# A change to a kernel

A Trainium2 kernel in raw Bass. Each change is traced through the code before it is run; then its result is given, and at the end why.

## The inputs

From the reference program:

~~~python
kernel_name = 'mk_flamingo_gated_d2_seqx_r4_fdd3f1'
~~~

The reference program's inputs, by name, type and shape:

~~~text
x: float32 [32, 128, 256]
ctx_1024: float32 [32, 128, 256]
mask_BxS2_ik0: int32 [32, 128]
g_xattn: float32 [2]
g_ffn: float32 [2]
L0_xattn_Wq: float32 [256, 256]
L0_xattn_bq: float32 [256]
L0_xattn_Wk: float32 [256, 256]
L0_xattn_bk: float32 [256]
L0_xattn_Wv: float32 [256, 256]
L0_xattn_bv: float32 [256]
L0_xattn_Wo: float32 [256, 256]
L0_xattn_bo: float32 [256]
L0_ffn_Wr: float32 [256, 8]
L0_ffn_br: float32 [8]
L0_ffn_W_up: float32 [4, 256, 682]
L0_ffn_b_up: float32 [4, 682]
L0_ffn_W_down: float32 [8, 682, 256]
L0_ffn_b_down: float32 [8, 256]
L1_xattn_w_sim: float32 [768]
L1_xattn_b_sim: float32 [1]
L1_xattn_W_qv: float32 [1024, 256]
L1_xattn_b_qv: float32 [256]
L1_ffn_wg: float32 [256, 8]
L1_ffn_W: float32 [8, 256, 256]
L1_ffn_b: float32 [8, 256]
~~~

## The kernel

This version passes the check below. Parts that the changes do not touch are left out, as marked.

~~~python
import numpy as np
import concourse.bass as bass
from concourse import mybir
from contextlib import ExitStack
F32 = mybir.dt.float32
BF16 = mybir.dt.bfloat16
I32 = mybir.dt.int32
ALU = mybir.AluOpType
ACT = mybir.ActivationFunctionType
AX = mybir.AxisListType
REDUCE_MAX = bass.bass_isa.ReduceOp.max
P = 128
BATCHES, SEQ, D = 32, 128, 256
TOKENS = BATCHES * SEQ
QUAD = 4
QT = QUAD * P
QUADS = TOKENS // QT
HALVES = D // P
HEADS, HD = 16, 16
EXPERTS = 8
CAP = TOKENS // EXPERTS
# ... lines 22 to 39 left out
def setup(nc, S, T):
    with ExitStack() as ctx:
        sem = ctx.enter_context(Semaphores(nc)).new
# ... lines 43 to 80 left out
def project_qkv(nc, S, T):
    with ExitStack() as ctx:
        sb = lambda n, s, d=F32: ctx.enter_context(nc.sbuf_tensor(n, s, d))
        sem = ctx.enter_context(Semaphores(nc)).new
# ... lines 85 to 90 left out
        xn = [sb(f"xn{i}", [P, QUAD, D]) for i in range(2)]
# ... lines 92 to 275 left out
TILES = TOKENS // P
# ... lines 277 to 287 left out
    def exists(self):
        return not isinstance(self.base, int) or 0 <= self.base * 4 + self.k < TILES
    def tile(self):
        return self.base * 4 + self.k
def wait(engine, semaphore, value):
    if not isinstance(value, int) or value > 0:
        engine.wait_ge(semaphore, value)
# ... lines 295 to 302 left out
def attention(nc, S, T):
    with ExitStack() as ctx:
        sb = lambda n, s, d=F32: ctx.enter_context(nc.sbuf_tensor(n, s, d))
        sem = ctx.enter_context(Semaphores(nc)).new
# ... lines 307 to 327 left out
        xn = [sb(f"b_xn{i}", [P, D]) for i in range(2)]
# ... lines 329 to 381 left out
            def emit(s):
                if s.k % 2 == 0 and s.plus(2).exists():
                    load_stacks(s.plus(2))
                if s.plus(1).exists():
                    load_tiles(s.plus(1))
                if s.plus(-1).exists():
                    sp.wait_ge(x1_s, s.count(1, 0))
                    sp.dma_start(x1_t[:, bass.ds(s.plus(-1).tile(), 1), :].rearrange("p a d -> p (a d)"),
                                 x1[(s.k - 1) % 2][:]).then_inc(x1_out[(s.k - 1) % 2], 16)
                if s.plus(-2).exists():
                    sp.wait_ge(xn_s, s.count(1, -1))
                    sp.dma_start(xn_t[:, bass.ds(s.plus(-2).tile(), 1), 0:D].rearrange("p a d -> p (a d)"),
                                 xn[s.k % 2][:]).then_inc(xn_out[s.k % 2], 16)
# ... lines 395 to 418 left out
            def emit(s):
                if s.plus(1).exists():
                    widen(s.plus(1))
                if s.exists():
                    slot = s.k % 2
                    pool.wait_ge(x_in_s[slot], s.dma(2))
                    nc.gpsimd.tensor_tensor(x_res[slot][:], x_res[slot][:], bo[:], ALU.add).then_inc(xb_s, 1)
                if s.plus(-1).exists():
                    pool.wait_ge(mom_s, s.count(1, 0))
                    nc.gpsimd.tensor_tensor(vareps[:], moments[(s.k - 1) % 2][:, 1:2], S["eps"][:, 0:1], ALU.add).then_inc(ve_s, 1)
                    pool.wait_ge(ve_s, s.count(1, 0))
                    wait(pool, xn_s, s.count(1, -1))
                    nc.gpsimd.tensor_tensor(rstd[:], vareps[:], S["minus_half"][:, 0:1], ALU.pow).then_inc(rstd_s, 1)
# ... lines 432 to 434 left out
        def _(dve):
# ... lines 436 to 458 left out
            def residual(s):
# ... lines 460 to 464 left out
                nc.vector.scalar_tensor_tensor(x1[slot][:], ps_o, S["tanh_g"][:, 0:1], x_res[slot][:],
                                               ALU.mult, ALU.add).then_inc(x1_s, 1)
# ... lines 467 to 470 left out
            def norm(s):
                slot = s.k % 2
                dve.wait_ge(rstd_s, s.count(1, 1))
                wait(dve, xnT_ps, s.count(1, -1))
                if s.plus(-2).exists():
                    dve.wait_ge(xn_out[slot], s.plus(-2).dma(2))
                nc.vector.tensor_scalar(xn[slot][:], x1[slot][:], moments[slot][:, 0:1], rstd[:],
                                        ALU.subtract, ALU.mult).then_inc(xn_s, 1)
            def emit(s):
                if s.plus(1).exists():
                    row_max(s.plus(1), 0)
                    row_max(s.plus(1), 1)
                if s.plus(-2).exists():
                    norm(s.plus(-2))
                if s.plus(1).exists():
                    row_max(s.plus(1), 2)
                    row_max(s.plus(1), 3)
                    split_max(s.plus(1))
                if s.plus(-1).exists():
                    normalise(s.plus(-1))
                    residual(s.plus(-1))
                if s.plus(1).exists():
                    max_out(s.plus(1))
# ... lines 494 to 501 left out
        def _(act):
            act.wait_ge(w_s, 64)
            def emit(s):
                if s.plus(-1).exists():
                    act.wait_ge(ctx_ps, s.count(1, 0))
                    wait(act, ctxT_ps, s.count(1, -1))
                    nc.scalar.activation(ctxT[:], ps_ctx[:], ACT.Copy).then_inc(ctxT_s, 1)
                if s.exists():
                    for g in range(4):
                        act.wait_ge(st_ps, s.count(4, g + 1))
                        if g < 2:
                            wait(act, ctx_ps, s.count(1, 0))
                        else:
                            act.wait_ge(av_s, s.count(3, g - 1))
                        nc.scalar.activation(probs[g % 2][:], ps_st[g % 2][:].rearrange("p (h q) -> p h q", h=4),
                                             ACT.Exp, scale=1.0 / HD ** 0.5).then_inc(exp_s, 1)
                if s.plus(-2).exists():
                    act.wait_ge(xnT_ps, s.count(1, -1))
                    wait(act, lg_ps, s.count(1, -2))
                    nc.scalar.activation(xnT[:], ps_xnT.rearrange("p (h t) -> p h t", h=HALVES), ACT.Copy).then_inc(xnT_s, 1)
                if s.plus(-1).exists():
                    act.wait_ge(aT_ps, s.count(1, 0))
                    wait(act, o_ps, s.count(1, -1))
                    nc.scalar.activation(attnT[:], ps_aT.rearrange("p (h t) -> p h t", h=HALVES), ACT.Copy).then_inc(aT_s, 1)
                if s.plus(-2).exists():
                    act.wait_ge(lg_ps, s.count(1, -1))
                    nc.scalar.activation(S["logitsT"][:, bass.ds(s.plus(-2).tile() * P, P)], ps_lg, ACT.Identity,
                                         bias=br[:]).then_inc(lg_s, 1)
            steps(act, emit, 2)
        @block.tensor
        def _(pe):
# ... lines 533 to 536 left out
            def scores(s, g):
# ... lines 538 to 540 left out
                wait(pe, max_s, s.count(4, g - 1))
# ... lines 542 to 545 left out
            def shifted(s, g):
                if g == 0:
                    pe.wait_ge(nmT_s, s.count(1, 1))
                wait(pe, exp_s, s.count(4, g - 1))
# ... lines 550 to 554 left out
            def context(s, g):
                pe.wait_ge(exp_s, s.count(4, g + 1))
                if g == 0:
                    pe.wait_ge(vw_s, s.count(1, 1))
                    wait(pe, ctxT_s, s.count(1, 0))
# ... lines 560 to 563 left out
            def emit(s):
# ... lines 565 to 580 left out
                if s.plus(-1).exists():
                    pe.wait_ge(ctxT_s, s.count(1, 0))
                    wait(pe, lg_s, s.count(1, -2))
# ... lines 584 to 586 left out
                if s.plus(-2).exists():
                    pe.wait_ge(xn_s, s.count(1, -1))
                    wait(pe, x1_s, s.count(1, -1))
# ... lines 590 to 594 left out
                if s.plus(-1).exists():
                    pe.wait_ge(attn_s, s.count(1, 0))
                    wait(pe, nmT_s, min_tile(s.count(1, 1)))
# ... lines 598 to 616 left out
            def max_T(s):
                pe.wait_ge(nm_s, s.count(1, 1))
                wait(pe, aT_s, s.count(1, -1))
# ... lines 620 to 631 left out
def route_top_k(nc, S, T):
    E, TT, N = EXPERTS, TOK_T, EXPERTS * TOK_T
    with ExitStack() as ctx:
        sb = lambda n, s, d=F32: ctx.enter_context(nc.sbuf_tensor(n, s, d))
        sem = ctx.enter_context(Semaphores(nc)).new
# ... lines 637 to 651 left out
        above, equal, chosen, early = (sb(n, [P, E, TT], BF16) for n in ("above", "equal", "chosen", "early"))
# ... lines 653 to 667 left out
        (lg_s, mx_s, sub_s, ex_s, sum_s, rec_s, sc_s, keyT_s, key_s, iota_s, tab_s, bit_s, thr0_s, cand_s, cnt_s, cntb_s, tot_s,
         step_s, thr_s, row_s, thrT_s, thrb_s, cmp_s, cnt1_s, red_s, scan_s, off_s, rank_s, early_s, mix_s, ch_s, cnt2_s, pos_s,
         posi_s, dg_s, dgb_s, hot_s, hotb_s, hotv_s, hott_s, idx_ps, idxf_s, idxi_s, out_s, in_s) = (
            sem("pc_" + n) for n in (
# ... lines 672 to 676 left out
        def _(sp):
# ... lines 678 to 681 left out
            sp.dma_start(T["idx"].rearrange("(e a b) -> a e b", e=E, a=32), idx_i[:]).then_inc(in_s, 16)
            sp.wait_ge(in_s, 16)
            sp.dma_start(S["idx"][:], T["idx"].rearrange("(e p c) -> p e c", e=E, p=P)).then_inc(in_s, 16)
            sp.wait_ge(in_s, 32)
        @block.gpsimd
        def _(pool):
# ... lines 688 to 701 left out
            for e in range(E):
# ... lines 703 to 705 left out
                nc.gpsimd.tensor_tensor(hot_v[e % 2][:, :, 1, :], hot_b[e % 2][:], tile_no[:], ALU.mult).then_inc(hott_s, 1)
        @block.scalar
        def _(act):
            act.wait_ge(sub_s, 1)
# ... lines 710 to 713 left out
        def _(dve):
# ... lines 715 to 729 left out
            V.tensor_tensor(ex[:], lg, tmax[:].unsqueeze(2).broadcast_to([P, TT, E]), ALU.subtract).then_inc(sub_s, 1)
            dve.wait_ge(ex_s, 1)
            V.tensor_reduce(tsum[:], ex[:], AX.X, ALU.add).then_inc(sum_s, 1)
# ... lines 733 to 735 left out
            V.tensor_tensor(score[:], ex[:], tsum[:].unsqueeze(2).broadcast_to([P, TT, E]), ALU.mult).then_inc(sc_s, 1)
            dve.wait_ge(key_s, 1)
            dve.wait_ge(bit_s, 8)
            with dve.Fori(0, KEY_BITS) as i:
# ... lines 740 to 747 left out
                V.tensor_scalar(step[:], ps_n[:, 0:1], CAP - 0.5, bit_f[:, bit], ALU.is_ge, ALU.mult).then_inc(step_s, 1)
# ... lines 749 to 758 left out
            def ranks(ps_c, done):
                tot = ps_c[:, N:]
                V.tensor_tensor_scan(scan[:].rearrange("p e t -> p (e t)"), S["keep"][:].rearrange("p e t -> p (e t)"), tot, 0.0,
                                     ALU.mult, ALU.add).then_inc(scan_s, 1)
# ... lines 763 to 765 left out
                V.tensor_tensor(rank[:], scan[:], ps_c[:, 0:N].rearrange("p (e t) -> p e t", e=E), ALU.add).then_inc(rank_s, 1)
# ... lines 767 to 769 left out
            V.tensor_reduce(n_above[:], ps_t[:, N:2 * N].rearrange("p (e t) -> p e t", e=E), AX.X, ALU.add).then_inc(red_s, 1)
            ranks(ps_c, 0)
            dve.wait_ge(red_s, 1)
            V.tensor_tensor(rank[:], rank[:], n_above[:].unsqueeze(2).broadcast_to([P, E, TT]), ALU.add).then_inc(early_s, 1)
            dve.wait_ge(early_s, 1)
            V.scalar_tensor_tensor(early[:].rearrange("p e t -> p (e t)"), rank[:].rearrange("p e t -> p (e t)"), CAP - 0.5,
                                   equal[:].rearrange("p e t -> p (e t)"), ALU.is_lt, ALU.mult).then_inc(mix_s, 1)
            dve.wait_ge(mix_s, 1)
            V.tensor_tensor(chosen[:], early[:], above[:], ALU.add).then_inc(ch_s, 1)
            dve.wait_ge(cnt2_s, 1)
            ranks(ps_i, 1)
            V.tensor_scalar(rank[:], rank[:], 2.0 * TOKENS, None, ALU.add).then_inc(pos_s, 1)
            dve.wait_ge(pos_s, 1)
            V.scalar_tensor_tensor(pos_i[:].rearrange("p e t -> p (e t)"), chosen[:].rearrange("p e t -> p (e t)"), -2.0 * TOKENS,
                                   rank[:].rearrange("p e t -> p (e t)"), ALU.mult, ALU.add).then_inc(posi_s, 1)
# ... lines 785 to 790 left out
            for e in range(E):
# ... lines 792 to 800 left out
                V.tensor_scalar(hot_v[par][:, :, 0, :], hot_b[par][:], part_no[:], None, ALU.mult).then_inc(hotv_s, 1)
# ... lines 802 to 804 left out
            V.scalar_tensor_tensor(idx_i[:], idx_f[:, :, 1, :], float(P), idx_f[:, :, 0, :], ALU.mult, ALU.add).then_inc(idxi_s, 1)
        @block.tensor
        def _(pe):
# ... lines 808 to 828 left out
            running_count(nc, flat(chosen), S["before"], S["ones_b"], ps_i).then_inc(cnt2_s, 1)
# ... lines 830 to 837 left out
def expert_choice_ffn(nc, S, T):
# ... lines 839 to 841 left out
    ST = CAP // P
    with ExitStack() as ctx:
        sb = lambda n, s, d=F32: ctx.enter_context(nc.sbuf_tensor(n, s, d))
        sem = ctx.enter_context(Semaphores(nc)).new
        ident = S["ident"]
        rows = [sb(f"rows{i}", [P, ST, ROW0]) for i in range(2)]
# ... lines 848 to 857 left out
        rows_in = [sem(f"pd_rows{i}") for i in range(2)]
        dn_in = [sem(f"pd_dn{i}") for i in range(2)]
        up_in = sem("pd_up")
        added = sem("pd_added")
        one_s, t_ps, gT_s, gate_s, u_ps, mid_s, y_ps, y_s, b_in = (sem("pd_" + n) for n in (
# ... lines 863 to 870 left out
        def _(sp):
            sp.wait_ge(one_s, 2)
            def emit(g, first, last):
                if not first:
                    sp.wait_ge(u_ps, g * 2 * MT)
                sp.dma_start(w_up[:], T["W_up"][bass.ds(g, 1)].rearrange("a (h p) f -> p (a h) f", p=P)).then_inc(up_in, 16)
                if not first:
                    sp.wait_ge(mid_s, g * 2 * MT)
                sp.dma_start(b_up[:, 0:MT - 1], T["b_up"][bass.ds(g, 1), 0:(MT - 1) * P].rearrange("a (m p) -> p (a m)", p=P),
                             allow_slow_non_contiguous=True).then_inc(b_in, 16)
                sp.dma_start(b_up[0:LAST, MT - 1:MT], T["b_up"][bass.ds(g, 1), (MT - 1) * P:].rearrange("a p -> p a"),
                             allow_slow_non_contiguous=True).then_inc(b_in, 16)
                for par in range(2):
                    if not first:
                        sp.wait_ge(y_ps, (g * 2 + (par - 1)) * (ST // 2))
                    e = bass.ds(g * 2 + par, 1)
                    sp.dma_start(w_dn[par][:, 0:MT - 1, :], T["W_down"][e, 0:(MT - 1) * P].rearrange("a (m p) d -> p (a m) d", p=P)
                                 ).then_inc(dn_in[par], 16)
                    sp.dma_start(w_dn[par][0:LAST, MT - 1, :], T["W_down"][e, (MT - 1) * P:].rearrange("a p d -> p (a d)")
                                 ).then_inc(dn_in[par], 16)
                    sp.dma_start(w_dn[par][LAST:LAST + 1, MT - 1, :], T["b_down"][e]).then_inc(dn_in[par], 16)
            groups(sp, emit)
        @block.gpsimd
        def _(pool):
            def gather(e, par, first):
# ... lines 896 to 898 left out
                for c in range(ST):
                    pool.indirect_dma_start(
                        out=rows[par][:, c, :], out_offset=None, in_=T["rows0"],
                        in_offset=bass.IndirectOffsetOnAxis(ap=S["idx"][:, e, c:c + 1], axis=0)).then_inc(rows_in[par], 16)
            def add(e, par):
                pool.wait_ge(y_s, (e + 1) * ST)
                if e:
                    pool.wait_ge(added, e * 16 * ST)
                for c in range(ST):
                    pool.indirect_dma_start(
                        out=T["resid"], out_offset=bass.IndirectOffsetOnAxis(ap=S["idx"][:, e, c:c + 1], axis=0),
                        in_=y[par][:, c, :], in_offset=None, compute_op=ALU.add).then_inc(added, 16)
            gather(0, 0, True)
            gather(1, 1, True)
            for e in range(EXPERTS):
                add(e, e % 2)
                if e + 2 < EXPERTS:
                    gather(e + 2, e % 2, False)
            pool.wait_ge(added, EXPERTS * 16 * ST)
        @block.vector
        def _(dve):
            for i in range(2):
                nc.vector.memset(mid[i][MT - 1][:], 1.0).then_inc(one_s, 1)
            def emit(g, first, last):
                for par in range(2):
                    e = g * 2 + par
                    dve.wait_ge(t_ps, e + 1)
                    if not first:
                        dve.wait_ge(u_ps, (e - 1) * MT)
                    nc.vector.tensor_copy(gT[par][:, 1, :], ps_t[1][:]).then_inc(gT_s, 1)
                    dve.wait_ge(rows_in[par], (g + 1) * 16 * ST)
                    nc.vector.tensor_scalar(gate[par][:], rows[par][:, :, bass.ds(g * 2 + (D + par), 1)].rearrange("p c a -> p (c a)"),
                                            S["tanh_g"][:, 2:3], None, ALU.mult).then_inc(gate_s, 1)
                    dve.wait_ge(gate_s, e + 1)
                    for c in range(ST):
                        if c % 2 == 0:
                            dve.wait_ge(y_ps, e * (ST // 2) + (c // 2 + 1))
                        if not first and c == 0:
                            dve.wait_ge(added, (e - 1) * 16 * ST)
                        nc.vector.tensor_scalar(y[par][:, c, :], ps_y[c // 2][:, c % 2 * D:(c % 2 + 1) * D], gate[par][:, c:c + 1],
                                                None, ALU.mult).then_inc(y_s, 1)
            groups(dve, emit)
        @block.scalar
        def _(act):
            act.wait_ge(one_s, 2)
            def emit(g, first, last):
                for par in range(2):
                    e = g * 2 + par
                    act.wait_ge(t_ps, e + 1)
                    if not first:
                        act.wait_ge(u_ps, (e - 1) * MT)
                    nc.scalar.activation(gT[par][:, 0, :], ps_t[0][:], ACT.Copy).then_inc(gT_s, 1)
                    act.wait_ge(b_in, (g + 1) * 32)
                    for m in range(MT):
                        n = P if m < MT - 1 else LAST
                        act.wait_ge(u_ps, e * MT + (m + 1))
                        if not first:
                            act.wait_ge(y_ps, (e - 1) * (ST // 2))
                        nc.scalar.activation(mid[par][m][0:n, :], ps_u[(par * MT + m) % 4][0:n, :], ACT.Silu,
                                             bias=b_up[0:n, m:m + 1]).then_inc(mid_s, 1)
            groups(act, emit)
        @block.tensor
        def _(pe):
            def turn(e, par, n16, first):
                pe.wait_ge(rows_in[par], n16)
                if not first:
                    pe.wait_ge(gT_s, e * 2)
                for h in range(HALVES):
                    for c in range(ST):
                        ins = nc.tensor.transpose(ps_t[h][:, c * P:(c + 1) * P], rows[par][:, c, h * P:(h + 1) * P], ident[:])
# ... lines 969 to 981 left out
            def down(g, e, par, first):
                pe.wait_ge(dn_in[par], (g + 1) * 48)
                pe.wait_ge(mid_s, (e + 1) * MT)
                for c in range(ST):
                    if c == 0 and not (first and par == 0):
                        pe.wait_ge(y_s, e * ST)
# ... lines 988 to 993 left out
            def emit(g, first, last):
                for par in range(2):
                    e = g * 2 + par
                    up(g, e, par, first)
                    if not (last and par == 1):
                        turn(e + 1, 1 - par, (g + (1 + par)) * 16 * ST, False)
                    down(g, e, par, first)
            turn(0, 0, 16 * ST, True)
            groups(pe, emit)
ROW1 = D + 4
DROPPED = 2 * TOKENS
def deep_steps(engine, emit, head, tail):
    for k in range(-head, 8):
        emit(Step(0, k))
    with engine.Fori(2, TILES // 4 - 1) as base:
# ... lines 1009 to 1012 left out
def bidirectional_attention(nc, S, T):
    E, HEAD, TAIL = EXPERTS, 3, 8
    with ExitStack() as ctx:
        sb = lambda n, s, d=F32: ctx.enter_context(nc.sbuf_tensor(n, s, d))
        four = lambda n, s, d=F32: [sb(f"{n}{i}", s, d) for i in range(4)]
        sem = ctx.enter_context(Semaphores(nc)).new
# ... lines 1019 to 1023 left out
        wg = sb("wg", [P, HALVES, EXPERTS])
# ... lines 1025 to 1038 left out
        row4 = four("d_row4", [P, D + 2])
        xn4, x4T = four("d_xn4", [P, D]), four("d_x4T", [P, HALVES, P])
        rows = sb("d_rows", [P, TILES, ROW1])
        lgT = sb("r_lgT", [EXPERTS, QUAD, P])
        prob, first = sb("r_prob", [P, QUAD, E]), sb("r_first", [P, QUAD, E])
        rev_i, rev = sb("r_rev_i", [P, QUAD, E], I32), sb("r_rev", [P, QUAD, E])
        base_i, base = sb("r_base_i", [P, QUAD, E], I32), sb("r_base", [P, QUAD, E])
        tok_i = sb("r_tok_i", [P, TILES], I32)
        tmax, tsum, inv_e, pmax, best = (sb("r_" + n, [P, QUAD]) for n in ("tmax", "tsum", "inv", "pmax", "best"))
        chosen = sb("r_chosen", [P, QUAD, E], BF16)
        seen = sb("r_seen", [P, E])
# ... lines 1050 to 1055 stand in the diff
        w_s, one_s, thb_s, tab_s = sem("pe_w"), sem("pe_one"), sem("pe_thb"), sem("pe_tab")
        x_in_s, c_in_s = [sem(f"pe_xin{i}") for i in range(4)], [sem(f"pe_cin{i}") for i in range(4)]
        (t_ps, enc_s, encT_s, cT_s, encW_s, sim_ps, max_s, exp_s, inv_s, an_s, a_ps, aT_s, hq_ps, hqT_s, ehqT_s, prod_s, s1_s, v_s,
         vmax_s, vsub_s, vexp_s, row_ps, invb_s, row_s, col_ps, col_s, wc_s, out_ps, x3_s, st_s, mom_s, ve_s, rstd_s, st4_s,
         mom4_s, ve4_s, rstd4_s, xn4_s, x4_ps, x4T_s, lg_ps, lg_s, xb_s, keep_s, stored_s) = (sem("pe_" + n) for n in (
# ... lines 1061 to 1068 stand in the diff
        out_t = T["out"].rearrange("(t p) d -> p t d", p=P)
        one = lambda ap: ap.rearrange("p a d -> p (a d)")
        def quad_of(s, k):
            return s.plus(-k)
        def at(u, per, extra):
            return u.base * per + (u.k // 4 * per + extra)
        @block.sync
        def _(sp):
            def load(s):
                slot4 = s.k % 4
                wait(sp, enc_s, s.count(1, -3))
                wait(sp, xb_s, s.count(1, -3))
                sp.dma_start(x_in[slot4][:], one(x_t[:, bass.ds(s.tile(), 1), :])).then_inc(x_in_s[slot4], 16)
                wait(sp, hq_ps, s.count(1, -3))
                sp.dma_start(c_in[slot4][:], one(c_t[:, bass.ds(s.tile(), 1), :])).then_inc(c_in_s[slot4], 16)
# ... lines 1084 to 1093 left out
            def emit(s):
                if s.exists() and s.plus(4).exists():
                    load(s.plus(4))
                u = quad_of(s, 7)
                if s.k % 4 == 3 and u.exists():
                    sp.wait_ge(keep_s, u.count(1, 4))
                    sp.dma_start(out_t[:, bass.ds(u.tile(), QUAD), :], rows[:, bass.ds(u.tile(), QUAD), 0:D]).then_inc(stored_s, 16)
# ... lines 1101 to 1103 left out
        def _(pool):
            G = nc.gpsimd
            for i in range(4):
                G.memset(enc[i][:, D:D + 1], 1.0).then_inc(one_s, 1)
            G.iota(rev_i[:], [[0, QUAD], [-1, E]], base=E, channel_multiplier=0).then_inc(tab_s, 1)
            G.iota(base_i[:], [[0, QUAD], [CAP, E]], base=-DROPPED, channel_multiplier=0).then_inc(tab_s, 1)
            G.iota(tok_i[:], [[-P, TILES]], base=TOKENS, channel_multiplier=-1).then_inc(tab_s, 1)
            def power(u, mom, mom_sem, ve, ve_sem, out, out_sem):
                pool.wait_ge(mom_sem, u.count(1, 1))
                G.tensor_tensor(ve[u.k % 4][:], mom[u.k % 4][:, 1:2], S["eps"][:, 0:1], ALU.add).then_inc(ve_sem, 1)
                pool.wait_ge(ve_sem, u.count(1, 1))
                G.tensor_tensor(out[u.k % 4], ve[u.k % 4][:], S["minus_half"][:, 0:1], ALU.pow).then_inc(out_sem, 1)
            rstd_out = [t[:] for t in rstd]
            rstd4_out = [t[:, D + 1:D + 2] for t in row4]
            def emit(s):
                slot4 = s.k % 4
                if s.exists():
                    pool.wait_ge(v_s, s.count(1, 1))
                    pool.wait_ge(x_in_s[slot4], s.dma(4))
                    wait(pool, x3_s, s.count(1, -3))
                    G.tensor_tensor(xb[slot4][:], x_in[slot4][:], b_qv[:], ALU.add).then_inc(xb_s, 1)
                    G.partition_all_reduce(v_max[slot4][:], v[slot4][:], P, REDUCE_MAX).then_inc(vmax_s, 1)
                u = s.plus(3)
                if u.exists():
                    power(u, moments, mom_s, vareps, ve_s, rstd_out, rstd_s)
                u = s.plus(2)
                if u.exists():
                    pool.wait_ge(enc_s, u.count(1, 1))
                    wait(pool, s1_s, u.count(1, -3))
                    G.tensor_tensor(prod[u.k % 4][:], enc[u.k % 4][:, 0:D], w1_row[:], ALU.mult).then_inc(prod_s, 1)
# ... lines 1134 to 1139 stand in the diff
                        pool.wait_ge(dest_s, at(u, 1, 1))
                        for j in (2 * k - 4, 2 * k - 3):
# ... lines 1142 to 1147 stand in the diff
            for tile in range(-HEAD, TILES + TAIL):
                emit(Step(0, tile))
            pool.wait_ge(sent_s, 16 * TILES)
        @block.vector
        def _(dve):
            V = nc.vector
            def statistics(u):
                i = u.k % 4
                dve.wait_ge(x_in_s[i], u.dma(4))
                V.bn_stats(stats[i][:], x_in[i][:]).then_inc(st_s, 1)
                settle(nc, S, dve, st_s, u.count(1, 1))
                V.bn_aggr(moments[i][:], stats[i][:]).then_inc(mom_s, 1)
            def normalise(u):
# ... lines 1161 to 1163 left out
                V.tensor_scalar(enc[i][:, 0:D], x_in[i][:], moments[i][:, 0:1], rstd[i][:],
                                ALU.subtract, ALU.mult).then_inc(enc_s, 1)
            def dot_w1(u):
                dve.wait_ge(prod_s, u.count(1, 1))
                V.tensor_reduce(s1[u.k % 4][:], prod[u.k % 4][:], AX.X, ALU.add).then_inc(s1_s, 1)
            def weigh(u):
                dve.wait_ge(encT_s, u.count(1, 1))
                for h in range(HALVES):
                    V.tensor_scalar(encW[u.k % 4][:, h, :], encT[u.k % 4][:, h, :], w_sim[:, 2, h:h + 1], w_sim[:, 1, h:h + 1],
                                    ALU.mult, ALU.add).then_inc(encW_s, 1)
            def row_max(u):
# ... lines 1175 to 1179 left out
                V.tensor_scalar(v[i][:], s1[i][:], b_sim[:], neg_max[i][:], ALU.add, ALU.subtract).then_inc(v_s, 1)
# ... lines 1181 to 1184 left out
            def context_row(u):
# ... lines 1186 to 1189 left out
                V.tensor_scalar(hc_row[i][:], ps_row[0:1, 0:D], inv_b[i][:], None, ALU.mult).then_inc(row_s, 1)
            def fold(u):
# ... lines 1192 to 1195 left out
                for h in range(HALVES):
                    V.scalar_tensor_tensor(w_c[i][:, h, :], w_f[:, 3, h, :], hc_col[i][:, h:h + 1], w_f[:, 0, h, :],
                                           ALU.mult, ALU.add).then_inc(wc_s, 1)
            def scale_a(u):
# ... lines 1200 to 1203 left out
                V.tensor_scalar(a_n[i][:], a_w[i][:], inv[i][:], None, ALU.mult).then_inc(an_s, 1)
            def product(u):
                i = u.k % 4
                dve.wait_ge(hqT_s, u.count(1, 1))
                V.tensor_tensor(ehqT[i][:], hqT[i][:], encT[i][:], ALU.mult).then_inc(ehqT_s, 1)
            def residual(u):
# ... lines 1210 to 1212 left out
                wait(dve, keep_s, u.count(1, -3))
                V.scalar_tensor_tensor(row4[i][:, 0:D], ps_out[:, 0:D], S["tanh_g"][:, 1:2], xb[i][:], ALU.mult, ALU.add).then_inc(x3_s, 1)
# ... lines 1215 to 1220 left out
            def normalise4(u):
# ... lines 1222 to 1225 left out
                V.tensor_scalar(xn4[i][:], row4[i][:, 0:D], moments4[i][:, 0:1], row4[i][:, D + 1:D + 2],
                                ALU.subtract, ALU.mult).then_inc(xn4_s, 1)
# ... lines 1228 to 1231 left out
            def link(u, i, ins):
                ins.then_inc(chain, 1)
                dve.wait_ge(chain, at(u, LINKS, i))
            def route_shift(u):
                dve.wait_ge(lt_ps, at(u, 1, 1))
                link(u, 1, V.tensor_reduce(tmax[:], route(0), AX.X, ALU.max))
                V.tensor_tensor(prob[:], route(0), over_e(tmax), ALU.subtract).then_inc(sub_s, 1)
            def route_choose(u):
                dve.wait_ge(pexp_s, at(u, 1, 1))
                link(u, 2, V.tensor_reduce(tsum[:], prob[:], AX.X, ALU.add))
                link(u, 3, V.reciprocal(inv_e[:], tsum[:]))
                link(u, 4, V.tensor_tensor(prob[:], prob[:], over_e(inv_e), ALU.mult))
                link(u, 5, V.tensor_reduce(pmax[:], prob[:], AX.X, ALU.max))
                link(u, 6, V.tensor_tensor(first[:], prob[:], over_e(pmax), ALU.is_equal))
                link(u, 7, V.tensor_tensor(first[:], first[:], rev[:], ALU.mult))
                link(u, 8, V.tensor_reduce(best[:], first[:], AX.X, ALU.max))
                V.tensor_tensor(chosen[:], first[:], over_e(best), ALU.is_equal).then_inc(chosen_s, 1)
            def route_place(u):
                dve.wait_ge(cnt_ps, at(u, 1, 1))
                link(u, 9, V.tensor_tensor(rank[:], route(1), seen[:].unsqueeze(1).broadcast_to([P, QUAD, E]), ALU.add))
                V.tensor_tensor(seen[:], seen[:], ps_route[:, 2 * QUAD * E:2 * QUAD * E + E], ALU.add)
                V.tensor_tensor(place[:], rank[:], base[:], ALU.add)
                link(u, 10, V.scalar_tensor_tensor(flat(kept), flat(rank), CAP - 0.5, flat(chosen), ALU.is_lt, ALU.mult))
# ... lines 1255 to 1261 stand in the diff
                dve.wait_ge(chain, at(u, LINKS, 14))
                V.memset(S["spare"][:], 0.0).then_inc(dest_s, 1)
            def emit(s):
                now = s.exists()
                if now:
                    dot_w1(s)
                    row_max(s)
                if s.plus(-1).exists():
                    context_row(s.plus(-1))
                if s.plus(-3).exists():
                    normalise4(s.plus(-3))
                if now:
                    scale_a(s)
                if s.plus(3).exists():
                    statistics(s.plus(3))
                if now:
                    sub_max(s)
                if s.plus(-2).exists():
                    residual(s.plus(-2))
                if s.plus(3).exists():
                    normalise(s.plus(3))
                if s.plus(-2).exists():
                    aggregate(s.plus(-2))
                if s.plus(1).exists():
                    weigh(s.plus(1))
                if s.plus(-1).exists():
                    fold(s.plus(-1))
                if now:
                    product(s)
                if s.k % 4 == 3 and quad_of(s, 7).exists():
                    route_shift(quad_of(s, 7))
                if s.k % 4 == 0 and quad_of(s, 8).exists():
                    route_choose(quad_of(s, 8))
                if s.k % 4 == 1 and quad_of(s, 9).exists():
                    route_place(quad_of(s, 9))
# ... lines 1297 to 1301 left out
            V.tensor_copy(rows[:, :, D + 3], tok_i[:]).then_inc(tab_s, 1)
# ... lines 1303 to 1306 left out
        def _(act):
            def copy(dst, src, s_):
                nc.scalar.activation(dst, src, ACT.Copy).then_inc(s_, 1)
            def emit(s):
# ... lines 1311 to 1319 left out
                if u4.exists():
                    act.wait_ge(xn4_s, u4.count(1, 1))
                    copy(one(rows[:, bass.ds(u4.tile(), 1), 0:D + 2]), row4[j][:], keep_s)
# ... lines 1323 to 1336 left out
                if u4.exists():
                    act.wait_ge(lg_ps, u4.count(1, 1))
                    wait(act, lt_ps, at(u4.plus(-j), 1, 0))
                    copy(lgT[:, j, :], ps_lg[0:EXPERTS, D:D + P], lg_s)
                u = quad_of(s, 7)
                if s.k % 4 == 3 and u.exists():
                    act.wait_ge(sub_s, at(u, 1, 1))
                    nc.scalar.activation(prob[:], prob[:], ACT.Exp).then_inc(pexp_s, 1)
            deep_steps(act, emit, HEAD, TAIL)
        @block.tensor
        def _(pe):
            M = nc.tensor
            def emit(s):
                i = s.k % 4
                if s.exists():
                    pe.wait_ge(encW_s, s.count(2, 2))
                    pe.wait_ge(cT_s, s.count(1, 1))
                    wait(pe, aT_s, s.count(1, 0))
# ... lines 1355 to 1358 left out
                if u.exists():
                    pe.wait_ge(vexp_s, u.count(1, 1))
                    wait(pe, row_s, u.count(1, 0))
                    M.matmul(ps_row[0:1, 0:D + 1], v_exp[u.k % 4][:], enc[u.k % 4][:], start=True, stop=True).then_inc(row_ps, 1)
                u = s.plus(-2)
                if u.exists():
                    pe.wait_ge(ehqT_s, u.count(1, 1))
                    pe.wait_ge(wc_s, u.count(2, 2))
                    wait(pe, x3_s, u.count(1, 0))
# ... lines 1368 to 1377 left out
                if u.exists():
# ... lines 1379 to 1381 left out
                    wait(pe, cT_s, u.count(1, 0))
# ... lines 1383 to 1388 left out
                if u.exists():
                    pe.wait_ge(xn4_s, u.count(1, 1))
                    wait(pe, lg_s, u.count(1, 0))
# ... lines 1392 to 1394 left out
                if s.plus(-1).exists():
                    u = s.plus(-1)
                    pe.wait_ge(row_s, u.count(1, 1))
                    wait(pe, col_s, u.count(1, 0))
# ... lines 1399 to 1401 left out
                if s.exists():
                    pe.wait_ge(aT_s, s.count(1, 1))
                    wait(pe, hqT_s, s.count(1, 0))
# ... lines 1405 to 1408 left out
                if u.exists():
                    pe.wait_ge(x4T_s, u.count(1, 1))
                    for h in range(HALVES):
                        ins = M.matmul(ps_lg[0:EXPERTS, D:D + P], wg[:, h, :], x4T[u.k % 4][:, h, :], start=(h == 0), stop=(h == HALVES - 1))
                    ins.then_inc(lg_ps, 1)
                u = quad_of(s, 7)
                if s.k % 4 == 3 and u.exists():
                    pe.wait_ge(lg_s, u.count(1, 4))
                    wait(pe, chain, at(u, 14, -4))
# ... lines 1418 to 1420 left out
                    ins.then_inc(lt_ps, 1)
                u = quad_of(s, 9)
                if s.k % 4 == 1 and u.exists():
                    pe.wait_ge(chosen_s, at(u, 1, 1))
                    C = QUAD * E
                    for t in range(QUAD):
                        M.matmul(ps_route[:, C + t * E:C + (t + 1) * E], S["before"][:], chosen[:, t, :], start=True, stop=(t == 0))
                        for r in range(t):
                            M.matmul(ps_route[:, C + t * E:C + (t + 1) * E], S["ones_b"][:], chosen[:, r, :], start=False, stop=(r == t - 1))
                    for t in range(QUAD):
                        ins = M.matmul(ps_route[:, 2 * C:2 * C + E], S["ones_b"][:], chosen[:, t, :], start=(t == 0), stop=(t == QUAD - 1))
                    ins.then_inc(cnt_ps, 1)
            pe.wait_ge(w_s, 96)
            deep_steps(pe, emit, HEAD, TAIL)
def first_choice_ffn(nc, S, T):
    ST = CAP // P
    with ExitStack() as ctx:
# ... lines 1438 to 1470 stand in the diff
                pool.wait_ge(idx_s, e + 1)
                for c in range(ST):
                    pool.wait_ge(y_s, e * ST + c + 1)
                    pool.indirect_dma_start(out=T["out"], out_offset=bass.IndirectOffsetOnAxis(ap=idx[e % 2][:, c:c + 1], axis=0),
                                            in_=y[e % 2][:, c, :], in_offset=None,
                                            bounds_check=TOKENS - 1, oob_is_err=False).then_inc(sent[e % 2], 16)
            for par in range(2):
                pool.wait_ge(sent[par], 16 * ST * EXPERTS // 2)
        @block.scalar
        def _(act):
            def emit(e, par, n16, first, last):
                for h in range(HALVES):
                    act.wait_ge(t_ps, e + 1)
# ... lines 1484 to 1498 stand in the diff
                    other = 1 - par
# ... lines 1500 to 1506 stand in the diff
                    nc.vector.tensor_tensor(yb[par][:, 2 * j:2 * j + 2, :], ps[4 + par * 2 + j][:].rearrange("p (c d) -> p c d", c=2),
# ... lines 1508 to 1517 stand in the diff
                pe.wait_ge(xn_s, (e + 1) * ST)
                if not first:
                    pe.wait_ge(rT_s, (e - 1) * 2)
                for h in range(HALVES):
                    for c in range(ST):
                        ins = nc.tensor.transpose(ps[par * 2 + h][:, c * P:(c + 1) * P], xn[par][:, c, h * P:(h + 1) * P], S["ident"][:])
                ins.then_inc(t_ps, 1)
            def emit(e, par, n16, first, last):
                if not last:
                    turn(e + 1, 1 - par, first and par == 0)
                pe.wait_ge(rT_s, (e + 1) * 2)
                pe.wait_ge(w_in[par], n16 * 2)
                if not first:
                    pe.wait_ge(yb_s, (e - 1) * 2)
                for c in range(ST):
                    for h in range(HALVES):
                        ins = nc.tensor.matmul(ps[4 + par * 2 + c // 2][:, c % 2 * D:(c % 2 + 1) * D], rT[par][:, h, c * P:(c + 1) * P],
                                               w[par][:, h, :], start=(h == 0), stop=(h == HALVES - 1))
# ... lines 1536 to 1542 stand in the diff
            return ctx.enter_context(nc.sbuf_tensor("s_" + name, shape, dtype))
        S = {name: keep(name, shape, dtype) for name, shape, dtype in (
            ("ident", [P, P], F32), ("ident_b", [P, P], BF16), ("minus_half", [P, QUAD], F32), ("eps", [P, QUAD], F32), ("spare", [P, 1], F32), ("tanh_g", [P, 4], F32),
            ("zero", [P, ROW1], F32), ("logitsT", [EXPERTS, TOKENS], F32), ("ones_b", [P, P], BF16), ("before", [P, P], BF16),
            ("keep", [P, EXPERTS, TILES], F32))}
        setup(nc, S, T)
        project_qkv(nc, S, T)
        attention(nc, S, T)
        with ExitStack() as routed:
            S["score"] = routed.enter_context(nc.sbuf_tensor("s_score", [P, TILES, EXPERTS], F32))
            S["idx"] = routed.enter_context(nc.sbuf_tensor("s_idx", [P, EXPERTS, CAP // P], I32))
# ... lines 1554 to 1557 left out
def kernel(**inputs):
    import concourse.bacc as bacc
    from concourse.bass_utils import run_bass_kernel_spmd
    laid = {
        "x": inputs["x"].reshape(TOKENS, D), "ctx": inputs["ctx_1024"].reshape(TOKENS, D), "mask": inputs["mask_BxS2_ik0"],
# ... lines 1563 to 1579 left out
    for name, shape, dtype in (
            ("mask_row", (TOKENS,), BF16), ("qparts", (2, D, TOKENS), BF16), ("kparts", (2, D, TOKENS), BF16), ("v", (TOKENS, D), F32),
            ("resid", (TOKENS, D), F32), ("rows0", (TOKENS, ROW0), F32), ("idx", (TOKENS,), I32),
            ("slots", (TOKENS, ROW1), F32)):
        T[name] = nc.dram_tensor("scratch_" + name, shape, dtype, kind="Internal").ap()
    T["out"] = nc.dram_tensor("result", (TOKENS, D), F32, kind="ExternalOutput").ap()
# ... lines 1586 to 1588 left out
~~~

## The check

Each version is built for the chip and then run in the instruction-level simulator with its race detector on. The run must end, and the outputs must be finite and agree with the reference within bounds. A version can fail by a data race, a semaphore race, a deadlock, NaN or inf, wrong values, a read of memory that it has not written, or a refusal by the build. The simulator fills memory that was never written with NaN and refuses most reads of bytes that still belong to an earlier tile. The race detector takes semaphore waits and drains, with what follows from them, as order. Queue order serves between TensorE's matmuls and transposes, except in the row-tile case below; on another engine it does not order a compute instruction's write after an earlier compute instruction's read, whatever the distance. It also counts as data races, when nothing orders them, two engines on one PSUM bank and 32-partition quadrant, reads included; two matmuls from different row tiles of one tiling mode into one bank and quadrant; and two Pool instructions in which different Q7 cores both read or both write the same 16 partitions, the cores being counted from each operand's start partition. A wait on an engine's compute instruction covers its earlier compute instructions. Most reads of SBUF or PSUM bytes last written under another tensor's name are refused, padding included.

## Change 1, to the kernel above

~~~diff
--- before.py
+++ after.py
@@ -1050,6 +1050,7 @@
         rank, kept, place = sb("r_rank", [P, QUAD, E]), sb("r_kept", [P, QUAD, E]), sb("r_place", [P, QUAD, E])
         slot = sb("r_slot", [P, QUAD])
         dest = sb("r_dest", [P, QUAD, 1], I32)
+        pool_spare = sb("r_pool_spare", [P, 1])
         ps = [ctx.enter_context(nc.psum_tensor(f"pe{i}", [P, 512], F32)) for i in range(8)]
         ps_t, ps_sim, ps_route, ps_hq, ps_out, ps_row, ps_col, ps_x4 = ps
         ps_a, ps_lg = ps_sim, ps_x4
@@ -1061,8 +1062,8 @@
             "t_ps", "enc", "encT", "cT", "encW", "sim_ps", "max", "exp", "inv", "an", "a_ps", "aT", "hq_ps", "hqT", "ehqT",
             "prod", "s1", "v", "vmax", "vsub", "vexp", "row_ps", "invb", "row", "col_ps", "col", "wc", "out_ps", "x3", "st", "mom", "ve",
             "rstd", "st4", "mom4", "ve4", "rstd4", "xn4", "x4_ps", "x4T", "lg_ps", "lg", "xb", "keep", "stored"))
-        lt_ps, sub_s, pexp_s, chosen_s, cnt_ps, dest_s, sent_s, chain = (sem("pr_" + n) for n in (
-            "lt_ps", "sub", "exp", "chosen", "cnt_ps", "dest", "sent", "chain"))
+        lt_ps, sub_s, pexp_s, chosen_s, cnt_ps, dest_s, sent_s, free_s, chain = (sem("pr_" + n) for n in (
+            "lt_ps", "sub", "exp", "chosen", "cnt_ps", "dest", "sent", "free", "chain"))
         block = ctx.enter_context(nc.Block())
         x_t = T["resid"].rearrange("(t p) d -> p t d", p=P)
         c_t = T["ctx"].rearrange("(t p) d -> p t d", p=P)
@@ -1134,6 +1135,10 @@
                 u = s.plus(-2)
                 if u.exists():
                     power(u, moments4, mom4_s, vareps4, ve4_s, rstd4_out, rstd4_s)
+                u = quad_of(s, 12)
+                if s.k % 4 == 0 and u.exists():
+                    pool.wait_ge(sent_s, at(u, 16 * QUAD, 16 * QUAD))
+                    G.memset(pool_spare[:], 0.0).then_inc(free_s, 1)
                 for k in (2, 3):
                     u = quad_of(s, 8 + k)
                     if s.k % 4 == k and u.exists():
@@ -1142,6 +1147,7 @@
                             pool.indirect_dma_start(out=T["slots"], out_offset=bass.IndirectOffsetOnAxis(ap=dest[:, j, :], axis=0),
                                                     in_=rows[:, u.tile() + j, :], in_offset=None,
                                                     bounds_check=TOKENS - 1, oob_is_err=False).then_inc(sent_s, 16)
+            G.memset(pool_spare[:], 0.0).then_inc(free_s, 1)
             pool.wait_ge(w_s, 96)
             G.tensor_scalar(b_qv[:], b_qv[:], S["tanh_g"][:, 1:2], None, ALU.mult).then_inc(thb_s, 1)
             pool.wait_ge(thb_s, 1)
@@ -1255,7 +1261,7 @@
                 link(u, 11, V.tensor_tensor(place[:], place[:], kept[:], ALU.mult))
                 V.tensor_scalar(rows[:, bass.ds(u.tile(), QUAD), D + 2], pmax[:], S["tanh_g"][:, 3:4], None, ALU.mult)
                 link(u, 12, V.tensor_reduce(slot[:], place[:], AX.X, ALU.add))
-                wait(dve, sent_s, at(u, 16 * QUAD, 0))
+                dve.wait_ge(free_s, at(u, 1, 1))
                 link(u, 13, V.tensor_scalar(dest[:, :, 0], slot[:], float(DROPPED), None, ALU.add))
                 dve.wait_ge(keep_s, u.count(1, 4))
                 V.memset(S["spare"][:], 0.0).then_inc(chain, 1)
@@ -1438,33 +1444,28 @@
         sb = lambda n, s, d=F32: ctx.enter_context(nc.sbuf_tensor(n, s, d))
         two = lambda n, s, d=F32: [sb(f"{n}{i}", s, d) for i in range(2)]
         sem = ctx.enter_context(Semaphores(nc)).new
-        rows, xn, rT = two("g_rows", [P, ST, ROW1]), two("g_xn", [P, ST, D]), two("g_rT", [P, HALVES, CAP])
+        rows, xn, rT = [sb(f"g_rows{i}", [P, ST, ROW1]) for i in range(4)], two("g_xn", [P, ST, D]), two("g_rT", [P, HALVES, CAP])
         w, bias = two("g_w", [P, HALVES, D]), two("g_b", [P, D])
         yb, y, idx = two("g_yb", [P, ST, D]), two("g_y", [P, ST, D]), two("g_idx", [P, ST], I32)
         ps = [ctx.enter_context(nc.psum_tensor(f"pg{i}", [P, 512], F32)) for i in range(8)]
-        in_s, w_in, sent = ([sem(f"pg_{n}{i}") for i in range(2)] for n in ("in", "w", "sent"))
+        w_in, sent = ([sem(f"pg_{n}{i}") for i in range(2)] for n in ("w", "sent"))
+        in_s = [sem(f"pg_in{i}") for i in range(4)]
         xn_s, t_ps, rT_s, y_ps, yb_s, y_s, idx_s = (sem("pg_" + n) for n in ("xn", "t_ps", "rT", "y_ps", "yb", "y", "idx"))
         block = ctx.enter_context(nc.Block())
         slots_t = T["slots"].rearrange("(c p) d -> p c d", p=P)
-        def pairs(engine, emit):
-            for par in range(2):
-                emit(par, par, 16, True, False)
-            with engine.Fori(1, EXPERTS // 2 - 1) as g:
-                for par in range(2):
-                    emit(g * 2 + par, par, g * 16 + 16, False, False)
-            for par in range(2):
-                emit(EXPERTS - 2 + par, par, 8 * EXPERTS, False, par == 1)
         @block.sync
         def _(sp):
             def emit(e, par, n16, first, last):
-                if not first:
-                    sp.wait_ge(y_s, (e - 1) * ST)
-                sp.dma_start(rows[par][:], slots_t[:, bass.ds(e * ST, ST), :]).then_inc(in_s[par], 16)
+                if e >= 4:
+                    sp.wait_ge(y_s, (e - 3) * ST)
+                sp.dma_start(rows[e % 4][:], slots_t[:, bass.ds(e * ST, ST), :]).then_inc(in_s[e % 4], 16)
                 if not first:
                     sp.wait_ge(y_ps, (e - 1) * 2)
+                    sp.wait_ge(yb_s, (e - 1) * 2)
                 sp.dma_start(w[par][:], T["W1"][bass.ds(e, 1)].rearrange("a (h p) n -> p (a h) n", p=P)).then_inc(w_in[par], 16)
                 sp.dma_start(bias[par][:], T["b1"][bass.ds(e, 1), :].rearrange("a n -> (a n)").partition_broadcast(P)).then_inc(w_in[par], 16)
-            pairs(sp, emit)
+            for e in range(EXPERTS):
+                emit(e, e % 2, 16 * (e // 2 + 1), e < 2, e == EXPERTS - 1)
         @block.gpsimd
         def _(pool):
             for e in range(EXPERTS):
@@ -1484,15 +1485,16 @@
                     if not first:
                         act.wait_ge(y_ps, (e - 1) * 2)
                     nc.scalar.activation(rT[par][:, h, :], ps[par * 2 + h][:], ACT.Copy).then_inc(rT_s, 1)
-            pairs(act, emit)
+            for e in range(EXPERTS):
+                emit(e, e % 2, 16 * (e // 2 + 1), e < 2, e == EXPERTS - 1)
         @block.vector
         def _(dve):
             def norm(e, par, n16, first):
-                dve.wait_ge(in_s[par], n16)
+                dve.wait_ge(in_s[e % 4], 16 * (e // 4 + 1))
                 if not first:
                     dve.wait_ge(t_ps, e - 1)
                 for c in range(ST):
-                    nc.vector.tensor_scalar(xn[par][:, c, :], rows[par][:, c, 0:D], rows[par][:, c, D:D + 1], rows[par][:, c, D + 1:D + 2],
+                    nc.vector.tensor_scalar(xn[par][:, c, :], rows[e % 4][:, c, 0:D], rows[e % 4][:, c, D:D + 1], rows[e % 4][:, c, D + 1:D + 2],
                                             ALU.subtract, ALU.mult).then_inc(xn_s, 1)
             def emit(e, par, n16, first, last):
                 if not last:
@@ -1500,7 +1502,7 @@
                     norm(e + 1, other, n16 + 16 * par, first and par == 0)
                 if not first:
                     dve.wait_ge(sent[par], (n16 - 16) * ST)
-                nc.vector.tensor_scalar(idx[par][:], rows[par][:, :, D + 3], -1.0, float(TOKENS), ALU.mult, ALU.add).then_inc(idx_s, 1)
+                nc.vector.tensor_scalar(idx[par][:], rows[e % 4][:, :, D + 3], -1.0, float(TOKENS), ALU.mult, ALU.add).then_inc(idx_s, 1)
                 dve.wait_ge(w_in[par], n16 * 2)
                 for j in range(2):
                     dve.wait_ge(y_ps, e * 2 + (j + 1))
@@ -1508,10 +1510,11 @@
                                             bias[par][:].unsqueeze(1).broadcast_to([P, 2, D]), ALU.add).then_inc(yb_s, 1)
                     dve.wait_ge(yb_s, e * 2 + (j + 1))
                     for c in (2 * j, 2 * j + 1):
-                        nc.vector.scalar_tensor_tensor(y[par][:, c, :], yb[par][:, c, :], rows[par][:, c, D + 2:D + 3],
-                                                       rows[par][:, c, 0:D], ALU.mult, ALU.add).then_inc(y_s, 1)
+                        nc.vector.scalar_tensor_tensor(y[par][:, c, :], yb[par][:, c, :], rows[e % 4][:, c, D + 2:D + 3],
+                                                       rows[e % 4][:, c, 0:D], ALU.mult, ALU.add).then_inc(y_s, 1)
             norm(0, 0, 16, True)
-            pairs(dve, emit)
+            for e in range(EXPERTS):
+                emit(e, e % 2, 16 * (e // 2 + 1), e < 2, e == EXPERTS - 1)
         @block.tensor
         def _(pe):
             def turn(e, par, first):
@@ -1536,7 +1539,8 @@
                     if c % 2:
                         ins.then_inc(y_ps, 1)
             turn(0, 0, True)
-            pairs(pe, emit)
+            for e in range(EXPERTS):
+                emit(e, e % 2, 16 * (e // 2 + 1), e < 2, e == EXPERTS - 1)
 def program(nc, T):
     with ExitStack() as ctx:
         def keep(name, shape, dtype=F32):
~~~

### Trace

1. Hunks in order.
- `pool_spare` [P, 1] F32 is allocated, and `free_s` is added to the routing semaphores.
- Pool `emit` gains, at `s.k % 4 == 0`, a wait on `sent_s` and a memset of `pool_spare` that increments `free_s`. One more such memset precedes `pool.wait_ge(w_s, 96)`.
- DVE replaces `wait(dve, sent_s, at(u, 16 * QUAD, 0))` by `dve.wait_ge(free_s, at(u, 1, 1))`.
- In `first_choice_ffn`, `rows` and `in_s` go from two to four. `pairs` gives way to Python loops on four engines.
- SP waits `y_s` only for `e >= 4`, and gains a `yb_s` wait before `w` and `bias`.
- DVE reads `rows[e % 4]` and waits `in_s[e % 4]`.

2. Does the `free_s` count reach each wait? Quad q's scatters are issued at steps 4q+10 (j = 0, 1) and 4q+11 (j = 2, 3). At step 4q+12, u.k = 4q, so the wait is `sent_s` >= 64q + 64, all four DMAs of quads 0 to q. The memset then brings `free_s` to q+2, counting the initial one.
- q = 0: DVE needs 1, given by the initial memset.
- q = 3: DVE needs 4; the initial memset plus steps 12, 16, 20 give 4.
- q = 7: DVE needs 8. Pool runs to tile 39, so s = 12, 16, ..., 36 gives seven memsets, plus one is 8.

In the DVE register loop, u = s.plus(-9) with k = 1 has u.k = -8, so `at(u, 1, 1)` is base - 2 + 1, which is q + 1 for q = base - 2. If a later k in that loop runs this part, the floor division still names the same quad when u is its first tile. The counts meet exactly.

3. Is `dest` safe from being overwritten while a scatter still reads its offsets? DVE writes `dest[:, :, 0]` for quad q after `free_s` >= q+1. That increment sits on a memset behind Pool's wait for `sent_s` >= 64q. The Trainium skill's DMA page says that only the full count of 16 per DMA means the transfer has landed. At step 4q+8 no scatter beyond quad q-1 has been issued, so 64q is the total possible and cannot be met by a later DMA. The chain is DMA, Pool wait, memset, DVE wait, and it orders the write.

4. Can Pool and DVE wait on each other? DVE waits no earlier than step 4q+9 for the memset of Pool step 4q+8. Before it, Pool needs in that step `v_s` (tile 4q+8), `mom_s` (4q+11), `enc_s` (4q+10) and `mom4_s` (4q+6). The DVE step 4q+8 emits `sub_max`, `statistics(s.plus(3))` and `aggregate(s.plus(-2))`, and step 4q+7 emits `normalise` for 4q+10. Pool's earlier `dest_s` wait, at 4q+7, is for quad q-1, which DVE finished placing one quad before. Pool's new wait concerns only DMAs already issued. No cycle closes.

5. Are the repeated writes of `pool_spare` ordered? All are Pool memsets from partition 0, so each Q7 core writes its own partitions. Between the initial one and the next lies `pool.wait_ge(thb_s, 1)`, on a later Pool instruction. Between later ones lies `pool.wait_ge(ve_sem, u.count(1, 1))` in `power`, also on Pool's own work. A wait on a compute instruction covers its engine's earlier compute instructions. Nobody reads the tensor. A GpSimd memset of [P, 1] F32 in SBUF is an ordinary one, as `enc` already gets.

6. Does the unrolling reproduce the old arguments? Old n16 was 16 for e = 0, 1, then g*16+16, then 64 for e = 6, 7. New `16 * (e // 2 + 1)` gives 16, 32, 48, 64. `first` is true for 0 and 1, and `last` only for 7. All four engines that used `pairs` are converted, and Pool already looped in Python. Integer indices serve in `bass.ds`.

7. Four row buffers. SP for e = 4 waits `y_s` >= 4, expert 0 finished (ST = 4); e = 7 waits 16, expert 3 finished. DVE is the only printed reader of `rows`: in `norm`, `idx` and the final `scalar_tensor_tensor`. The last `y_s` covers the earlier reads on that engine. `in_s[0]` reaches 16 for e = 0 and 32 for e = 4, matching `16 * (e // 4 + 1)`. The second DMA is issued only after expert 0's waits have passed, so its increments cannot satisfy the first wait.

8. The dropped SP wait `y_s >= (e - 1) * ST` also guarded `bias` and `w`. For e = 2 the new `yb_s` >= 2 says that both additions of expert 0 have read `bias[0]`, and `y_ps` >= 2 says that PE has read `w[0]`. For e = 7 both are 12, expert 5 done. `w_in[par]` stays unambiguous: both consumers passed their waits before those counts.

9. Did that dropped wait order anything on DVE itself? Previously `norm(e)`, through `in_s`, followed `y_s` of e-2, so `yb[par]` could be rewritten after its reads. That transitive path is gone; now row e merely follows expert e-4. Is `yb[par]` still protected? In `emit(e)`, `dve.wait_ge(sent[par], (n16 - 16) * ST)` precedes the addition. For e = 2 it asks 64, four scatters of expert 0. Pool issues each after `pool.wait_ge(y_s, e * ST + c + 1)`, up to 4. So expert 0's reads of `yb[0]` are complete, and the same wait covers `y[par]` and `idx[par]`. For e = 7 it asks 192, three experts of that parity. The race suspicion is closed by that wait.

10. `xn[par]` is rewritten in `norm(e)` after `t_ps` >= e-1, the transpose of e-2. PSUM reuse keeps `rT_s` >= (e-1)*2 and `yb_s` >= (e-1)*2 on PE, and ACT keeps `y_ps` before writing `rT`. These did not lean on the removed order.

11. Can SP block the others? DVE's `emit(e)` first needs rows e+1, which SP issues after the w loads of e. Those wait on PE and DVE for e-2. The `emit(e-2)` there needs rows e-1 and the w and `bias` loads of e-2, issued earlier. Rows e+1 also wait on `y_s` of e-3, which is older. Trip e = 2 needs expert 0, which needs rows 0 and 1 and w 0, all unconditional. No cycle.

12. Space: two more rows buffers add 2 * 4 * 260 * 4 = 8,320 bytes. The phase's own tensors come to about 56 KiB, plus a few tens for `S`, far below the limit. The new names are filled whole by DMA before any read.

13. Weighing. No fault was met. The riskiest access is the rewrite of `yb[par]` once the row loads run ahead; `dve.wait_ge(sent[par], (n16 - 16) * ST)` closes it. Next is `dest`, closed by the `free_s` chain. Residual doubt lies in the left-out part of `deep_steps` and the unseen semaphore helper. The forecast is a pass.

Verdict before the run: it passes the check (chance of passing: 90 in 100).

### Result

The version passed the check.

## Why change 1 passed

A near version failed with a data race:

~~~text
RaceCondition: Single-core race (core 0)
WRITE(g_b0) without proper synchronization with prior op READ(g_b0) which is DVE instruction #1822, but this WRITE is only synchronized with DVE instructions through #1817. The current op is SDMA packets on HWDGE queue of SP (qSPDynamicHW) engines 0,1,2,3,4,5,6,7,8,9,10,11,12,13,14,15 (#437 on engine 0).
Prior Instruction I-8239 : DVE TensorTensor wait:S[pg_y_ps]>=2 out=[dt.float32@g_yb0_set+512:[[1024, 128], [1, 512]]] in=[dt.float32@pg5_set:[[512, 128], [1, 512]], dt.float32@g_b0_set:[[256, 128], [0, 2], [1, 256]]] op=AluOpType.add  update:S[pg_yb]++1
[cut]
~~~

From that version to this one:

~~~diff
--- before.py
+++ after.py
@@ -1462,4 +1462,5 @@
                 if not first:
                     sp.wait_ge(y_ps, (e - 1) * 2)
+                    sp.wait_ge(yb_s, (e - 1) * 2)
                 sp.dma_start(w[par][:], T["W1"][bass.ds(e, 1)].rearrange("a (h p) n -> p (a h) n", p=P)).then_inc(w_in[par], 16)
                 sp.dma_start(bias[par][:], T["b1"][bass.ds(e, 1), :].rearrange("a n -> (a n)").partition_broadcast(P)).then_inc(w_in[par], 16)
~~~

The riskiest place is the reload of `bias[par]` in `first_choice_ffn`. Before the change, `sp.wait_ge(y_s, (e - 1) * ST)` stood ahead of every later row load, so the `bias` load behind it in SP's stream also followed all DVE work of expert e-2. With four row buffers that wait became `(e - 3) * ST`, and only for `e >= 4`.

The remaining `y_ps` wait covers PE's reads of `w`. DVE's addition, which reads `bias`, starts only after `y_ps`. The added `sp.wait_ge(yb_s, (e - 1) * 2)` restores the order: at e = 2 it asks 2, both additions of expert 0; at e = 7 it asks 12, experts 0 to 5.

The near version lacks exactly this line. Its message names a WRITE of `g_b0` from SP's queue against DVE instruction #1822, I-8239, which waits `pg_y_ps` >= 2 and increments `pg_yb`: expert 0's second addition. The write is likely the load for e = 2, synchronised only through #1817.

The deciding rule, from the check and the code, is that a DMA overwrite of what a compute instruction reads must be ordered after the last such read, by semaphore waits and drains or what follows from them. The rewrite of `yb[par]` is likewise held by `dve.wait_ge(sent[par], (n16 - 16) * ST)`.

On a chip. No chip run of this version is shown, and a pass in the simulator leaves that open.

The trace in hindsight. The forecast was right. Step 8 decided it: it names the dropped wait's second duty, and `yb_s` as its replacement. The near version's failure confirms that the line is needed. Step 13 ranks `yb[par]` as riskiest; that access is sound.

Step 12 is false in small parts. "about 56 KiB": the phase's tensors come to 55,584 bytes, 54.3 KiB. "The new names are filled whole by DMA": `pool_spare` is filled by a memset and never read. Neither alters its conclusion.

The doubt over `deep_steps`, whose loop is partly left out, and over the unseen semaphore helper is settled by the pass for this check. Step 4 rests partly on left-out lines for `aggregate` and `sub_max`. It passes over `row_max`, which step 4q+8 also emits and below whose `def` the increment of `v_s` is printed; its conclusion stands either way.

To carry over. When deeper buffering loosens a wait, list every later DMA on that queue that relied on it, and check that each reused buffer still waits on its own last reader; here `y_ps` covered `w` on PE, but not `bias` on DVE.
